# A change to a kernel

A Trainium2 kernel in raw Bass. Each change is traced through the code before it is run; then its result is given, and at the end why.

## The inputs

The reference program's inputs, by name, type and shape:

~~~text
x: float32 [128, 32, 512]
cond_128: float32 [128, 128]
fside_S_0: float32 [32]
L0_cond_weight: float32 [32, 8, 9]
L0_cond_c_weight: float32 [32, 128]
L0_ffn_base_W: float32 [512, 512]
L0_ffn_base_b: float32 [512]
L0_ffn_router_W: float32 [15, 512]
L0_ffn_router_b: float32 [15]
L0_ffn_A: float32 [8, 16, 512]
L0_ffn_B: float32 [8, 512, 16]
L0_ffn_expert_map: int32 [15]
~~~

## The kernel

This version passes the check below. Parts that the changes do not touch are left out, as marked.

~~~python
from contextlib import ExitStack
import concourse.bass as bass
from concourse import mybir
F32 = mybir.dt.float32
BF16 = mybir.dt.bfloat16
F32R = mybir.dt.float32r
I32 = mybir.dt.int32
ALU = mybir.AluOpType
ACT = mybir.ActivationFunctionType
AX_X = mybir.AxisListType.X
P = 128
N, C, L = 128, 32, 512
TAPS, GROUPS, PAD = 9, 4, 4
E, R = 8, 16
ROUTES = 2 * E - 1
TOP = E
LORA_SCALE = 32.0 / 16.0
LOWEST = -3.0e38
CG = C // GROUPS
BP = P // CG
Q = P // CG
TILES = N * C // P
BLK = L // BP
BLKI = BLK + 1
MK = BLK // 2
EDGE = P // 2
START = 4
RUNS = BP // 4
HR = E * R
FRONT = HR + ROUTES + 1
WIDE = FRONT + L
BANK = 512
HALF = L // 2
XRING = 4
URING = 4
UNROLL = 4
WARM_UP, WARM_BETWEEN = 9, 3
W_OWN, W_REACH = (0, 2, 4, 6), (1, 3, 5, 7)
W_SUM, W_QUARTERS = (8, 9, 11, 12), (10, 13)
W_ALL = 14
W_PIECES = (slice(0, 2), slice(2, 4), slice(4, 8), slice(8, 11), slice(11, 14))
def build(nc, x_first, x_units, x_edges, x_rows, conv_w, cond, wide_w, up_w, biases, expert_map, out):
    ctx = ExitStack()
    with ctx:
        def sb(name, shape, dt=F32):
            return ctx.enter_context(nc.sbuf_tensor(name, shape, dt))
        def pb(name, shape):
            return ctx.enter_context(nc.psum_tensor(name, shape, F32))
        def sem(name):
            return ctx.enter_context(nc.semaphore(name))
        conv_sb = sb("conv_sb", [P, W_ALL, P])
        conv_hi = sb("conv_hi", [P, W_ALL, P], F32R)
        conv_lo = sb("conv_lo", [P, W_ALL, P], F32R)
        cond_in_sb = sb("cond_in_sb", [P, N + C + GROUPS])
        cond_t_sb = cond_in_sb[:, 0:N]
        cond_w_in_sb = cond_in_sb[:, N:N + C].rearrange("p (g o) -> p g o", g=GROUPS)
        conv_b_sb = cond_in_sb[:, N + C:]
        cond_w_sb = sb("cond_w_sb", [P, GROUPS, BP, CG])
        cond_sb = sb("cond_sb", [P, GROUPS, N])
        wide_sb = sb("wide_sb", [P, RUNS, WIDE])
        wide_hi = sb("wide_hi", [P, RUNS, WIDE], F32R)
        wide_lo = sb("wide_lo", [P, RUNS, WIDE], F32R)
        biases_sb = sb("biases_sb", [P, L + ROUTES])
        base_b_sb = biases_sb[:, 0:L]
        router_b_sb = biases_sb[:, L:]
        up_sb = sb("up_sb", [P, L])
        up_hi = sb("up_hi", [P, L], F32R)
        up_lo = sb("up_lo", [P, L], F32R)
        map_i = sb("map_i", [P, ROUTES], I32)
        map_f = sb("map_f", [P, ROUTES])
# ... lines 71 to 86 left out
        y_hi = [sb(f"y_hi{i}", [P, RUNS, P], F32R) for i in range(2)]
        y_lo = [sb(f"y_lo{i}", [P, RUNS, P], F32R) for i in range(2)]
        logits = [sb(f"logits{i}", [P, ROUTES]) for i in range(2)]
        minus_best = [sb(f"minus_best{i}", [P, 1]) for i in range(2)]
        top = [sb(f"top{i}", [P, TOP]) for i in range(2)]
        exps = [sb(f"exps{i}", [P, ROUTES]) for i in range(2)]
        total = [sb(f"total{i}", [P, 1]) for i in range(2)]
        inv = [sb(f"inv{i}", [P, 1]) for i in range(2)]
# ... lines 95 to 108 left out
        cond_ps = hwt_bank[:, :].rearrange("p (g n) -> p g n", g=GROUPS)
        conv_w_in = [sem(f"conv_w_in{i}") for i in range(len(W_PIECES))]
        cond_in = sem("cond_in")
        cond_w_ready = sem("cond_w_ready")
        wide_in = [sem(f"wide_in{i}") for i in range(RUNS)]
        up_in = sem("up_in")
        biases_in = sem("biases_in")
        map_in = sem("map_in")
        zeros_ready = sem("zeros_ready")
        conv_hi_ready = sem("conv_hi_ready")
        conv_lo_first = sem("conv_lo_first")
        conv_lo_ready = sem("conv_lo_ready")
        x_loaded = [sem(f"x_loaded{i}") for i in range(START)]
        x_hi_ready = sem("x_hi_ready")
        x_lo_first = sem("x_lo_first")
        x_lo_ready = sem("x_lo_ready")
        cond_summed = sem("cond_summed")
        cond_biased = sem("cond_biased")
# ... lines 127 to 130 left out
        map_ready = sem("map_ready")
# ... lines 132 to 147 left out
        conv_done = sem("conv_done")
        y_rows_ready = sem("y_rows_ready")
        y_ready = sem("y_ready")
        y_hi_ready = sem("y_hi_ready")
        y_lo_first = sem("y_lo_first")
        y_lo_ready = sem("y_lo_ready")
        front_done = sem("front_done")
        linear_done = sem("linear_done")
        logits_ready = sem("logits_ready")
        top_ready = sem("top_ready")
        best_ready = sem("best_ready")
        exps_ready = sem("exps_ready")
        inv_ready = sem("inv_ready")
# ... lines 161 to 171 left out
        def steps_of(eng, step):
            for t in range(UNROLL):
                step(t, t, t // 2, t // 4)
            with eng.Fori(1, TILES // UNROLL - 2) as group:
                for k in range(UNROLL):
                    step(group * UNROLL + k, k, group * (UNROLL // 2) + k // 2, group)
            for t in range(TILES - 2 * UNROLL, TILES + 1):
                step(t, t % UNROLL, t // 2, t // 4)
        def from_tile(t, least):
            return not isinstance(t, int) or t >= least
        def up_to_tile(t, most):
            return not isinstance(t, int) or t <= most
        def x_low(ops, i, ready):
            ops.tensor_tensor(x_lo[i][:, :, :], x_in[i][:, :, :], x_hi[i][:, :, :].bitcast(F32),
                              ALU.subtract).then_inc(ready, 1)
# ... lines 187 to 190 left out
        def sums_of(t, k):
            if isinstance(t, int) and t >= TILES - 2:
                return conv_banks[:, :, :] if t == TILES - 2 else wide_ps[0][:, :, :]
            return wide_ps[k % 2][:, :, :]
# ... lines 195 to 200 left out
        def rest_of(t, k):
            return sums_of(t, k)[:, 0, FRONT + HALF:FRONT + HALF + ROUTES]
        def weight_of(t, k):
            return sums_of(t, k)[:, 0, FRONT + HALF + 2 * E:FRONT + HALF + 2 * E + ROUTES]
        block = ctx.enter_context(nc.Block())
        @block.sync
        def _(sync):
            def load_wide(r):
                sync.dma_start(wide_sb[:, r, :], wide_w[:, r, :]).then_inc(wide_in[r], 16)
            def load_x(i):
                sync.dma_start(x_in[i][:, :, :], x_first[i]).then_inc(x_loaded[i], 16)
            def load_conv(piece):
                own = W_PIECES[piece]
                sync.dma_start(conv_sb[:, own, :], conv_w[:, own, :])\
                    .then_inc(conv_w_in[piece], 16)
            def load_terms(t, i):
                sync.dma_start(terms[i][:, :, :, :], x_units[t - START])\
                    .then_inc(terms_loaded[i], 16)
            def load_edges(p, j):
                sync.dma_start(edges[j][:, :, :, :], x_edges[p - START // 2])\
                    .then_inc(edges_loaded[j], 16)
# ... lines 222 to 230 left out
            load_x(2)
            sync.wait_ge(wide_in[1], 16)
            load_x(3)
            load_terms(START, 0)
            sync.dma_start(biases_sb[:, :], biases.partition_broadcast(P)).then_inc(biases_in, 16)
            sync.wait_ge(wide_in[3], 16)
            load_conv(3)
            load_edges(START // 2, 0)
            load_terms(START + 1, 1)
            sync.dma_start(up_sb[:, :], up_w).then_inc(up_in, 16)
            sync.wait_ge(x_loaded[3], 16)
            sync.dma_start(xr[0][:, :], x_rows[0]).then_inc(xr_loaded[0], 16)
            load_terms(START + 2, 2)
            load_edges(START // 2 + 1, 1)
            sync.dma_start(xr[1][:, :], x_rows[1]).then_inc(xr_loaded[1], 16)
            load_conv(4)
            load_terms(START + 3, 3)
            def step(t, k, p, q):
                if from_tile(t, 2):
                    sync.wait_ge(out_added, t - 1)
                    sync.dma_start(out[t - 2], xr[(k - 2) % XRING][:, :])\
                        .then_inc(stored[(k - 2) % XRING], 16)
                if from_tile(t, 1) and up_to_tile(t, TILES - 2):
                    i = (k + 1) % XRING
                    if from_tile(t, 3):
                        sync.wait_ge(stored[i], (t - 3 - i) * 4 + 16)
                    sync.dma_start(xr[i][:, :], x_rows[t + 1]).then_inc(xr_loaded[i], 16)
                if up_to_tile(t, TILES - 9):
                    sync.wait_ge(terms_lo_ready, t + 1)
                    load_terms(t + 8, k % URING)
                    if k % 2 == 0:
                        sync.wait_ge(edge_lo_ready, p + 1)
                        load_edges(p + 4, k // 2)
# ... lines 264 to 268 left out
            for i in range(XRING):
                sync.wait_ge(stored[i], 16 * (TILES // XRING + (1 if i == last else 0)))
        @block.scalar
        def _(act):
            for piece in range(2):
                own = W_PIECES[piece]
                act.dma_start(conv_sb[:, own, :], conv_w[:, own, :]).then_inc(conv_w_in[piece], 16)
            act.wait_ge(zeros_ready, 1)
            nc.scalar.activation(zero_exp[:, :], zeros[:, 0:1], ACT.Exp)
            act.dma_start(cond_in_sb[:, :], cond).then_inc(cond_in, 16)
            act.dma_start(map_i[:, :], expert_map.partition_broadcast(P)).then_inc(map_in, 16)
            def conv_high(piece):
                own = W_PIECES[piece]
                act.wait_ge(conv_w_in[piece], 16)
                nc.scalar.activation(conv_hi[:, own, :], conv_sb[:, own, :], ACT.Copy)\
                    .then_inc(conv_hi_ready, 1)
            def x_high(i):
                act.wait_ge(x_loaded[i], 16)
                nc.scalar.activation(x_hi[i][:, :, :], x_in[i][:, :, :], ACT.Copy)\
                    .then_inc(x_hi_ready, 1)
            def wide_high(runs):
                for r in runs:
                    act.wait_ge(wide_in[r], 16)
                    nc.scalar.activation(wide_hi[:, r, :], wide_sb[:, r, :], ACT.Copy)\
                        .then_inc(wide_hi_ready, 1)
            def exponentials(t, k):
                act.wait_ge(best_ready, t + 1)
                nc.scalar.activation(exps[k % 2][:, :], logits[k % 2][:, :], ACT.Exp,
                                     bias=minus_best[k % 2][:, 0:1],
                                     accum_out=total[k % 2][:, :]).then_inc(exps_ready, 1)
            def odd_up(t, i):
                act.wait_ge(terms_loaded[i], (t - START - i) * (16 // URING) + 16)
                if from_tile(t, START + 1):
                    act.wait_ge(differences_ready, t - START)
                nc.scalar.copy(odd_ps, terms[i][:, 1, :, :]).then_inc(odd_ready, 1)
# ... lines 304 to 315 left out
            def y_high(t, k):
                act.wait_ge(y_ready, t + 1)
                if from_tile(t, 2):
                    act.wait_ge(linear_done, t - 1)
                nc.scalar.activation(y_hi[k % 2][:, :, :], y[k % 2][:, :, :], ACT.Copy)\
                    .then_inc(y_hi_ready, 1)
            def hw_high(t, k):
                if from_tile(t, 2):
                    act.wait_ge(out_done, t - 1)
                act.wait_ge(hwt_done, t + 1)
                nc.scalar.activation(hw_hi[k % 2][:, :], hwt_of(t), ACT.Copy)\
                    .then_inc(hw_hi_ready, 1)
            conv_high(0)
            x_high(0)
            wide_high(range(1))
            conv_high(1)
            x_high(1)
            wide_high(range(1, RUNS - 1))
            y_high(0, 0)
            wide_high(range(RUNS - 1, RUNS))
            conv_high(2)
            x_high(2)
            x_high(3)
            odd_up(START, 0)
            y_high(1, 1)
            exponentials(0, 0)
            terms_high(START, 0)
            conv_high(3)
            edge_high(START // 2, 0)
            act.wait_ge(up_in, 16)
            nc.scalar.activation(up_hi[:, :], up_sb[:, :], ACT.Copy, scale=LORA_SCALE)\
                .then_inc(up_hi_ready, 1)
            def step(t, k, p, q):
                if from_tile(t, 1) and up_to_tile(t, TILES - 2):
                    y_high(t + 1, k + 1)
                if isinstance(t, int) and t == TILES - 1:
                    exponentials(t, k)
                    hw_high(t - 1, k - 1)
                    return
                if from_tile(t, 1):
                    hw_high(t - 1, k - 1)
                if from_tile(t, 1) and up_to_tile(t, TILES - 1):
                    exponentials(t, k)
                if from_tile(t, 1) and up_to_tile(t, TILES - 5):
                    terms_high(t + 4, k)
                    if k % 2 == 0:
                        edge_high(p + 2, k // 2)
                if up_to_tile(t, TILES - 6):
                    odd_up(t + 5, (k + 1) % URING)
                if isinstance(t, int) and t == 1:
                    conv_high(4)
# ... lines 367 to 371 left out
        def _(pool):
# ... lines 373 to 382 left out
            def conv_low_later(piece):
                pool.wait_ge(conv_hi_ready, piece + 1)
                conv_low(nc.gpsimd, piece, conv_lo_ready)
            def x_low_later(i):
                pool.wait_ge(x_hi_ready, i + 1)
                x_low(nc.gpsimd, i, x_lo_ready)
            conv_low_later(1)
            x_low_later(1)
            pool.wait_ge(map_in, 16)
            nc.gpsimd.tensor_copy(map_f[:, :], map_i[:, :]).then_inc(map_ready, 1)
            conv_low_later(2)
            x_low_later(2)
            x_low_later(3)
            def bias_rows(t, k):
                pool.wait_ge(xr_loaded[k], (t - k) * 4 + 16)
                nc.gpsimd.tensor_tensor(xr[k][:, :], xr[k][:, :], base_b_sb[:, :], ALU.add)\
                    .then_inc(xr_biased, 1)
            def terms_low(t, i):
                pool.wait_ge(terms_hi_ready, t - START + 1)
                nc.gpsimd.tensor_tensor(terms_lo[i % 2][:, :, :, :], terms[i][:, :, :, :],
                                        terms_hi[i % 2][:, :, :, :].bitcast(F32), ALU.subtract)\
                    .then_inc(terms_lo_ready, 1)
            def edge(p, j):
                pool.wait_ge(edges_loaded[j], (p - START // 2 - j) * 8 + 16)
                nc.gpsimd.tensor_tensor(edges[j][:, 0, :, :], edges[j][:, 0, :, :],
                                        edges[j][:, 1, :, :], ALU.subtract).then_inc(edge_ready, 1)
            def edge_low(p, j):
                pool.wait_ge(edge_hi_ready, p - START // 2 + 1)
                nc.gpsimd.tensor_tensor(edge_lo[:, :, :], edges[j][:, 0, :, :],
                                        edge_hi[:, :, :].bitcast(F32), ALU.subtract)\
                    .then_inc(edge_lo_ready, 1)
            def y_low(t, k, tiles=1):
                pool.wait_ge(y_hi_ready, t + 1)
                nc.gpsimd.tensor_tensor(y_lo[k % 2][:, :, :], y[k % 2][:, :, :],
                                        y_hi[k % 2][:, :, :].bitcast(F32), ALU.subtract)\
                    .then_inc(y_lo_ready, tiles)
            y_low(1, 1, 2)
            edge(START // 2, 0)
            conv_low_later(3)
            def step(t, k, p, q):
                if isinstance(t, int) and t == 0:
                    terms_low(t + 4, k)
                    edge_low(p + 2, k // 2)
                    pool.wait_ge(biases_in, 16)
                    bias_rows(t, k)
                    return
                if isinstance(t, int) and t == 1:
                    y_low(t + 1, k + 1)
                    bias_rows(t, k)
                else:
                    if up_to_tile(t, TILES - 1):
                        bias_rows(t, k)
                    if up_to_tile(t, TILES - 2):
                        y_low(t + 1, k + 1)
                if up_to_tile(t, TILES - 5):
                    terms_low(t + 4, k)
                    if k % 2 == 0:
                        edge_low(p + 2, k // 2)
                    elif up_to_tile(t, TILES - 7):
                        edge(p + 3, 1 - k // 2)
                if isinstance(t, int) and t == 1:
                    conv_low_later(4)
            steps_of(pool, step)
        @block.tensor
        def _(pe):
            def keep_warm(bank, count):
                for n in range(count):
                    nc.tensor.matmul(bank, zeros[:, 0:P], zeros[:, :], start=True, stop=True)
            X_HIGH, X_W_REST, X_REST = (conv_hi, x_hi), (conv_lo, x_hi), (conv_hi, x_lo)
            def conv_first(t, products=(X_HIGH, X_W_REST, X_REST)):
                for w, a in products:
                    for j, blocks in ((W_OWN[t], t % 2), (W_REACH[t], 1 - t % 2)):
                        mm = nc.tensor.matmul(first_ps[:, t % 2, :, :], w[:, j, :],
                                              a[t][:, :, blocks:blocks + BLK],
                                              start=w is conv_hi and a is x_hi and j == W_OWN[t],
                                              stop=a is x_lo and j == W_REACH[t])
                return mm
            def conv_first_late(t):
                pe.wait_ge(x_lo_ready, t)
                pe.wait_ge(conv_lo_ready, 2)
                pe.wait_ge(y_rows_ready, t - 1)
                conv_first(t).then_inc(conv_done, 1)
            def conv(t, g, p):
                h = g % 2
                pe.wait_ge(terms_lo_ready, t - START + 1)
# ... lines 468 to 483 left out
            FRONT_BANK, NEXT_BANK = 0, 1
            HIGH, W_REST, Y_REST = (y_hi, wide_hi), (y_hi, wide_lo), (y_lo, wide_hi)
            def linear(t, k, runs, banks=(FRONT_BANK, NEXT_BANK),
                       products=(HIGH, W_REST, Y_REST), last=(RUNS - 1, Y_REST)):
                for r in runs:
                    for product in products:
                        a, w = product
                        for b in banks:
                            columns = (0, FRONT + HALF) if b == FRONT_BANK else (FRONT + HALF, WIDE)
                            mm = nc.tensor.matmul(
                                sums_of(t, k)[:, b, 0:columns[1] - columns[0]], a[k % 2][:, r, :],
                                w[:, r, columns[0]:columns[1]],
                                start=r == 0 and product is HIGH,
                                stop=r == last[0] and product is last[1])
                return mm
            def cond_sums(groups):
                for g in groups:
                    mm = nc.tensor.matmul(cond_ps[:, g, :],
                                          cond_w_sb[:, g, :, :].rearrange("p r o -> p (r o)"),
                                          cond_t_sb[:, :], start=True, stop=True)
                mm.then_inc(cond_summed, 1)
# ... lines 505 to 529 left out
            for t in range(2):
# ... lines 531 to 540 left out
                else:
                    pe.wait_ge(conv_lo_ready, 1)
                    conv_first(t, (X_W_REST,))
                    pe.wait_ge(x_lo_ready, 1)
                conv_first(t, (X_REST,)).then_inc(conv_done, 1)
            pe.wait_ge(cond_biased, 1)
            cond_sums(range(2, GROUPS))
            keep_warm(wide_ps[1][:, 1, :], WARM_BETWEEN)
            def first_step():
                runs = range(RUNS)
                pe.wait_ge(y_hi_ready, 1)
                for r in runs:
                    pe.wait_ge(wide_hi_ready, r + 1)
                    linear(0, 0, (r,), products=(HIGH,))
                for r in runs[:RUNS // 2]:
                    pe.wait_ge(wide_lo_ready, r + 1)
                    linear(0, 0, (r,), products=(W_REST,))
                pe.wait_ge(y_lo_first, 1)
                linear(0, 0, runs, products=(Y_REST,), last=(RUNS - 1, W_REST))
                pe.wait_ge(wide_lo_ready, RUNS)
                for bank, done in ((FRONT_BANK, front_done), (NEXT_BANK, linear_done)):
                    linear(0, 0, runs[RUNS // 2:], (bank,), (W_REST,), (RUNS - 1, W_REST))\
                        .then_inc(done, 1)
                conv_first_late(2)
                conv_first_late(3)
            def last_steps(t, k):
                if t == TILES - 2:
                    pe.wait_ge(y_lo_ready, t + 1)
                    pe.wait_ge(y_rows_ready, TILES)
                    linear(t, k, range(RUNS), (FRONT_BANK,)).then_inc(front_done, 1)
                    turn_hw(t - 1, k - 1)
                    linear(t, k, range(2), (NEXT_BANK,))
                    pe.wait_ge(y_lo_ready, t + 2)
                    pe.wait_ge(out_added, t - 1)
                    linear(t + 1, k + 1, range(RUNS), (FRONT_BANK,)).then_inc(front_done, 1)
                    up(t - 1, k - 1)
                    linear(t, k, range(2, RUNS), (NEXT_BANK,)).then_inc(linear_done, 1)
                elif t == TILES - 1:
                    turn_hw(t - 1, k - 1)
                    linear(t, k, range(RUNS), (NEXT_BANK,)).then_inc(linear_done, 1)
                    turn_hw(t, k)
                    up(t - 1, k - 1)
                else:
                    up(t - 1, k - 1, ((FRONT_BANK,), (NEXT_BANK,)))
            def step(t, k, p, q):
                runs = range(RUNS)
                if isinstance(t, int) and t >= TILES - 2:
                    return last_steps(t, k)
                if isinstance(t, int) and t == 0:
                    first_step()
                else:
                    pe.wait_ge(y_lo_ready, t + 1)
                    if from_tile(t, 2):
                        pe.wait_ge(out_added, t - 1)
                    linear(t, k, runs, (FRONT_BANK,)).then_inc(front_done, 1)
                    turn_hw(t - 1, k - 1)
                    linear(t, k, runs[:3], (NEXT_BANK,))
                    up(t - 1, k - 1)
                    linear(t, k, runs[3:], (NEXT_BANK,)).then_inc(linear_done, 1)
                if from_tile(t, 1) and up_to_tile(t, TILES - 4):
                    conv(t + 3, (k + 3) % GROUPS, p + 2)
            steps_of(pe, step)
        @block.vector
        def _(dve):
            def add_out(t, k):
                dve.wait_ge(xr_biased, t + 1)
                dve.wait_ge(out_done, t + 1)
                rows = xr[k][:, :].rearrange("p (b n) -> p b n", b=2)
                nc.vector.tensor_tensor(rows, linear_sums(t, k), rows, ALU.add)\
                    .then_inc(out_added, 1)
            def condition_first(t):
                dve.wait_ge(conv_done, t + 1)
                c = cond_sb[:, t, 0:Q]
                nc.vector.tensor_tensor(
                    y_rows[t % 2][:, :, :, :],
                    first_ps[:, t % 2, :, :].rearrange("p n (k a) -> p n a k", a=2),
                    c.unsqueeze(2).unsqueeze(3).to_broadcast([P, Q, 2, MK]), ALU.add)\
                    .then_inc(y_rows_ready, 1)
            def condition(t, g, q):
                h = g % 2
                shared, other = 1 - h, h
                rows = y_rows[h]
                reached = slice(EDGE, P) if h == 0 else slice(0, EDGE)
                dve.wait_ge(conv_done, t + 1)
                c = cond_sb[:, g, bass.ds(q * Q, Q)]
                nc.vector.tensor_tensor(rows[:, :, shared, :], conv_ps[:, h, 0, :, :],
                                        c.unsqueeze(2).to_broadcast([P, Q, MK]), ALU.add)\
                    .then_inc(common_ready, 1)
                dve.wait_ge(common_ready, t - START + 1)
                nc.vector.tensor_tensor(rows[:, :, other, :], conv_ps[:, h, 1, :, :],
                                        rows[:, :, shared, :], ALU.add).then_inc(own_ready, 1)
                dve.wait_ge(own_ready, t - START + 1)
                nc.vector.tensor_tensor(rows[reached, :, shared, :], edge_ps[reached],
                                        rows[reached, :, shared, :], ALU.add)\
                    .then_inc(y_rows_ready, 1)
            def difference(t, i):
                dve.wait_ge(odd_ready, t - START + 1)
                nc.vector.tensor_tensor(terms[i][:, 0, :, :], terms[i][:, 0, :, :], odd_ps,
                                        ALU.subtract).then_inc(differences_ready, 1)
            def choose(t, k):
                i = k % 2
                dve.wait_ge(front_done, t + 1)
                nc.vector.tensor_tensor(logits[i][:, :], sums_of(t, k)[:, 0, HR:HR + ROUTES],
                                        router_b_sb[:, :], ALU.add).then_inc(logits_ready, 1)
                dve.wait_ge(logits_ready, t + 1)
                nc.vector.tensor_reduce(minus_best[i][:, :], logits[i][:, :], AX_X, ALU.max,
                                        negate=True).then_inc(best_ready, 1)
                nc.vector.max(top[i][:, :], logits[i][:, :]).then_inc(top_ready, 1)
            def mark(t, k):
                i = k % 2
                if not from_tile(t, 1):
                    dve.wait_ge(top_ready, 1)
                nc.vector.match_replace(rest_of(t, k), top[i][:, :], logits[i][:, :], LOWEST)\
                    .then_inc(rest_ready, 1)
            def weigh(t, k):
                i = k % 2
                dve.wait_ge(exps_ready, t + 1)
                nc.vector.reciprocal(inv[i][:, :], total[i][:, :]).then_inc(inv_ready, 1)
                dve.wait_ge(rest_ready, t + 1)
                nc.vector.scalar_tensor_tensor(out=weight_of(t, k), in0=rest_of(t, k),
                                               scalar=LOWEST, in1=exps[i][:, :],
                                               op0=ALU.is_equal, op1=ALU.mult)\
                    .then_inc(weight_ready, 1)
                dve.wait_ge(weight_ready, t + 1)
                nc.vector.tensor_tensor(spread[i][:, :, :], is_expert[:, :, :],
                                        weight_of(t, k).unsqueeze(1).to_broadcast([P, E, ROUTES]),
                                        ALU.mult).then_inc(spread_ready, 1)
                dve.wait_ge(spread_ready, t + 1)
                nc.vector.tensor_reduce(expert_w[i][:, :], spread[i][:, :, :], AX_X, ALU.add)\
                    .then_inc(expert_w_ready, 1)
                if from_tile(t, 2):
                    dve.wait_ge(hwt_done, t - 1)
                dve.wait_ge(inv_ready, t + 1)
                dve.wait_ge(expert_w_ready, t + 1)
                nc.vector.scalar_tensor_tensor(
                    out=hw[i][:, :].rearrange("p (e r) -> p e r", e=E),
                    in0=sums_of(t, k)[:, 0, 0:HR].rearrange("p (e r) -> p e r", e=E),
                    scalar=inv[i][:, 0:1],
                    in1=expert_w[i][:, :].unsqueeze(2).to_broadcast([P, E, R]),
                    op0=ALU.mult, op1=ALU.mult).then_inc(hw_ready, 1)
            def turn(t, k):
                dve.wait_ge(y_rows_ready, t + 1)
                if from_tile(t, 2):
                    dve.wait_ge(y_lo_ready, t - 1)
                nc.vector.transpose(
                    y[k % 2][:, :, :].rearrange("p r (n o) -> p n r o", n=Q),
                    y_rows[k % 2][:, :, :, :].rearrange("p n a k -> p n (a k)"))\
                    .then_inc(y_ready, 1)
            def hw_low(t, k):
                if from_tile(t, 1) and up_to_tile(t, TILES - 2):
                    dve.wait_ge(top_ready, t + 2)
                dve.wait_ge(hw_hi_ready, t + 1)
                if from_tile(t, 2):
                    dve.wait_ge(out_done, t - 1)
                nc.vector.tensor_tensor(hw_lo[k % 2][:, :], hwt_of(t),
                                        hw_hi[k % 2][:, :].bitcast(F32), ALU.subtract)\
                    .then_inc(hw_lo_ready, 1)
# ... lines 698 to 701 left out
            def wide_low(r):
                dve.wait_ge(wide_hi_ready, r + 1)
                nc.vector.tensor_tensor(wide_lo[:, r, :], wide_sb[:, r, :],
                                        wide_hi[:, r, :].bitcast(F32), ALU.subtract)\
                    .then_inc(wide_lo_ready, 1)
            def bias_condition(n):
                groups = slice(2 * n, 2 * n + 2)
                dve.wait_ge(cond_summed, n + 1)
                nc.vector.tensor_tensor(
                    cond_sb[:, groups, :], cond_ps[:, groups, :],
                    conv_b_sb[:, groups].unsqueeze(2).to_broadcast([P, 2, N]), ALU.add)\
                    .then_inc(cond_biased, 1)
                dve.wait_ge(cond_biased, n + 1)
            wide_low(0)
            dve.wait_ge(map_ready, 1)
            for e in range(E):
                nc.vector.tensor_scalar(is_expert[:, e, :], map_f[:, :], float(e), None,
                                        ALU.is_equal).then_inc(is_expert_ready, 1)
            bias_condition(0)
            condition_first(0)
            turn(0, 0)
            wide_low(1)
            dve.wait_ge(y_hi_ready, 1)
            nc.vector.tensor_tensor(y_lo[0][:, :, :], y[0][:, :, :],
                                    y_hi[0][:, :, :].bitcast(F32), ALU.subtract)\
                .then_inc(y_lo_first, 1)
            wide_low(2)
            wide_low(3)
            condition_first(1)
            turn(1, 1)
            bias_condition(1)
            difference(START, 0)
            dve.wait_ge(biases_in, 16)
            choose(0, 0)
            mark(0, 0)
            dve.wait_ge(is_expert_ready, E)
            weigh(0, 0)
            def step(t, k, p, q):
                if isinstance(t, int) and t < START - 2:
                    condition_first(t + 2)
                elif up_to_tile(t, TILES - 3):
                    condition(t + 2, (k + 2) % GROUPS, q + (k + 2) // GROUPS)
                if up_to_tile(t, TILES - 3):
                    turn(t + 2, k + 2)
                if isinstance(t, int) and t == 0:
                    dve.wait_ge(up_hi_ready, 1)
                    nc.vector.scalar_tensor_tensor(out=up_lo[:, :], in0=up_sb[:, :],
                                                   scalar=LORA_SCALE,
                                                   in1=up_hi[:, :].bitcast(F32), op0=ALU.mult,
                                                   op1=ALU.subtract).then_inc(up_lo_ready, 1)
                    return hw_low(0, 0)
                if isinstance(t, int) and t == 1:
                    add_out(0, 0)
                if up_to_tile(t, TILES - 5):
                    difference(t + 4, k)
                if up_to_tile(t, TILES - 1):
                    choose(t, k)
                if isinstance(t, int) and t == TILES - 1:
                    add_out(t - 2, (k - 2) % UNROLL)
                    dve.wait_ge(top_ready, t + 1)
                    mark(t, k)
                    weigh(t, k)
                    hw_low(t - 1, k - 1)
                    return
                if from_tile(t, 2):
                    hw_low(t - 1, k - 1)
                if isinstance(t, int) and t == 1:
                    dve.wait_ge(top_ready, t + 1)
                if up_to_tile(t, TILES - 1):
                    mark(t, k)
                    weigh(t, k)
                if from_tile(t, 2) and up_to_tile(t, TILES - 3):
                    add_out(t - 1, (k - 1) % UNROLL)
            steps_of(dve, step)
            add_out(TILES - 2, (TILES - 2) % UNROLL)
            dve.wait_ge(xr_biased, TILES)
# ... lines 778 to 782 left out
def kernel(x, cond_128, fside_S_0, L0_cond_weight, L0_cond_c_weight, L0_ffn_base_W, L0_ffn_base_b,
# ... lines 784 to 826 left out
    given = {
# ... lines 828 to 830 left out
        "x_rows": x.reshape(N // Q, Q, GROUPS, CG, L).transpose(0, 2, 1, 3, 4).reshape(TILES, P, L),
        "conv_w": conv.reshape(W_ALL, P, P).transpose(1, 0, 2),
        "cond": np.concatenate([np.asarray(cond_128).T, np.asarray(L0_cond_c_weight).T,
                                np.tile(np.asarray(fside_S_0).reshape(GROUPS, CG).T, (BP, 1))],
                               axis=1),
        "wide_w": np.concatenate(columns, axis=2),
        "up_w": np.asarray(L0_ffn_B).transpose(0, 2, 1).reshape(E * R, L),
        "biases": np.concatenate([L0_ffn_base_b, L0_ffn_router_b]),
        "expert_map": L0_ffn_expert_map,
    }
    nc = bacc.Bacc("TRN2", target_bir_lowering=False, num_devices=1)
    arrays, args = {}, []
    for name, a in given.items():
        a = np.ascontiguousarray(a)
        arrays[name] = a
        args.append(nc.dram_tensor(name, a.shape, mybir.dt.from_np(a.dtype),
                                   kind="ExternalInput").ap())
    out = nc.dram_tensor("out", (TILES, P, L), F32, kind="ExternalOutput").ap()
# ... lines 849 to 853 left out
~~~

## The check

Each version is built for the chip and then run in the instruction-level simulator with its race detector on. The run must end, and the outputs must be finite and agree with the reference within bounds. A version can fail by a data race, a semaphore race, a deadlock, NaN or inf, wrong values, a read of memory that it has not written, or a refusal by the build. The simulator fills memory that was never written with NaN and refuses most reads of bytes that still belong to an earlier tile.

## Change 1, to the kernel above

~~~diff
--- before.py
+++ after.py
@@ -34,12 +34,12 @@
 XRING = 4
 URING = 4
 UNROLL = 4
-WARM_UP, WARM_BETWEEN = 9, 3
+WARM_UP, WARM_BETWEEN = 9, 2
 W_OWN, W_REACH = (0, 2, 4, 6), (1, 3, 5, 7)
 W_SUM, W_QUARTERS = (8, 9, 11, 12), (10, 13)
 W_ALL = 14
 W_PIECES = (slice(0, 2), slice(2, 4), slice(4, 8), slice(8, 11), slice(11, 14))
-def build(nc, x_first, x_units, x_edges, x_rows, conv_w, cond, wide_w, up_w, biases, expert_map, out):
+def build(nc, x_first, x_units, x_edges, x_rows, conv_w, cond, wide_w, up_w, base_b, expert_map, out):
     ctx = ExitStack()
     with ctx:
         def sb(name, shape, dt=F32):
@@ -51,18 +51,17 @@
         conv_sb = sb("conv_sb", [P, W_ALL, P])
         conv_hi = sb("conv_hi", [P, W_ALL, P], F32R)
         conv_lo = sb("conv_lo", [P, W_ALL, P], F32R)
-        cond_in_sb = sb("cond_in_sb", [P, N + C + GROUPS])
+        cond_in_sb = sb("cond_in_sb", [P, N + C + GROUPS + ROUTES])
         cond_t_sb = cond_in_sb[:, 0:N]
         cond_w_in_sb = cond_in_sb[:, N:N + C].rearrange("p (g o) -> p g o", g=GROUPS)
-        conv_b_sb = cond_in_sb[:, N + C:]
+        conv_b_sb = cond_in_sb[:, N + C:N + C + GROUPS]
+        router_b_sb = cond_in_sb[:, N + C + GROUPS:]
         cond_w_sb = sb("cond_w_sb", [P, GROUPS, BP, CG])
         cond_sb = sb("cond_sb", [P, GROUPS, N])
         wide_sb = sb("wide_sb", [P, RUNS, WIDE])
         wide_hi = sb("wide_hi", [P, RUNS, WIDE], F32R)
         wide_lo = sb("wide_lo", [P, RUNS, WIDE], F32R)
-        biases_sb = sb("biases_sb", [P, L + ROUTES])
-        base_b_sb = biases_sb[:, 0:L]
-        router_b_sb = biases_sb[:, L:]
+        base_b_sb = sb("base_b_sb", [P, L])
         up_sb = sb("up_sb", [P, L])
         up_hi = sb("up_hi", [P, L], F32R)
         up_lo = sb("up_lo", [P, L], F32R)
@@ -112,7 +111,7 @@
         cond_w_ready = sem("cond_w_ready")
         wide_in = [sem(f"wide_in{i}") for i in range(RUNS)]
         up_in = sem("up_in")
-        biases_in = sem("biases_in")
+        base_b_in = sem("base_b_in")
         map_in = sem("map_in")
         zeros_ready = sem("zeros_ready")
         conv_hi_ready = sem("conv_hi_ready")
@@ -232,12 +231,12 @@
             sync.wait_ge(wide_in[1], 16)
             load_x(3)
             load_terms(START, 0)
-            sync.dma_start(biases_sb[:, :], biases.partition_broadcast(P)).then_inc(biases_in, 16)
             sync.wait_ge(wide_in[3], 16)
             load_conv(3)
             load_edges(START // 2, 0)
             load_terms(START + 1, 1)
             sync.dma_start(up_sb[:, :], up_w).then_inc(up_in, 16)
+            sync.dma_start(base_b_sb[:, :], base_b.partition_broadcast(P)).then_inc(base_b_in, 16)
             sync.wait_ge(x_loaded[3], 16)
             sync.dma_start(xr[0][:, :], x_rows[0]).then_inc(xr_loaded[0], 16)
             load_terms(START + 2, 2)
@@ -270,12 +269,14 @@
                 sync.wait_ge(stored[i], 16 * (TILES // XRING + (1 if i == last else 0)))
         @block.scalar
         def _(act):
-            for piece in range(2):
+            def load_conv(piece):
                 own = W_PIECES[piece]
                 act.dma_start(conv_sb[:, own, :], conv_w[:, own, :]).then_inc(conv_w_in[piece], 16)
+            load_conv(0)
+            act.dma_start(cond_in_sb[:, :], cond).then_inc(cond_in, 16)
+            load_conv(1)
             act.wait_ge(zeros_ready, 1)
             nc.scalar.activation(zero_exp[:, :], zeros[:, 0:1], ACT.Exp)
-            act.dma_start(cond_in_sb[:, :], cond).then_inc(cond_in, 16)
             act.dma_start(map_i[:, :], expert_map.partition_broadcast(P)).then_inc(map_in, 16)
             def conv_high(piece):
                 own = W_PIECES[piece]
@@ -291,7 +292,15 @@
                     act.wait_ge(wide_in[r], 16)
                     nc.scalar.activation(wide_hi[:, r, :], wide_sb[:, r, :], ACT.Copy)\
                         .then_inc(wide_hi_ready, 1)
+            def bias_condition(n):
+                act.wait_ge(cond_summed, n + 1)
+                for g in range(2 * n, 2 * n + 2):
+                    nc.scalar.activation(cond_sb[:, g, :], cond_ps[:, g, :], ACT.Identity,
+                                         bias=conv_b_sb[:, g:g + 1]).then_inc(cond_biased, 1)
             def exponentials(t, k):
+                act.wait_ge(top_ready, t + 1)
+                nc.scalar.activation(minus_best[k % 2][:, :], top[k % 2][:, 0:1], ACT.Copy,
+                                     scale=-1.0).then_inc(best_ready, 1)
                 act.wait_ge(best_ready, t + 1)
                 nc.scalar.activation(exps[k % 2][:, :], logits[k % 2][:, :], ACT.Exp,
                                      bias=minus_best[k % 2][:, 0:1],
@@ -330,12 +339,14 @@
             wide_high(range(1))
             conv_high(1)
             x_high(1)
-            wide_high(range(1, RUNS - 1))
+            bias_condition(0)
+            wide_high(range(1, 2))
             y_high(0, 0)
-            wide_high(range(RUNS - 1, RUNS))
+            wide_high(range(2, RUNS))
             conv_high(2)
             x_high(2)
             x_high(3)
+            bias_condition(1)
             odd_up(START, 0)
             y_high(1, 1)
             exponentials(0, 0)
@@ -346,13 +357,15 @@
             nc.scalar.activation(up_hi[:, :], up_sb[:, :], ACT.Copy, scale=LORA_SCALE)\
                 .then_inc(up_hi_ready, 1)
             def step(t, k, p, q):
+                if isinstance(t, int) and t == 1:
+                    hw_high(0, 0)
                 if from_tile(t, 1) and up_to_tile(t, TILES - 2):
                     y_high(t + 1, k + 1)
                 if isinstance(t, int) and t == TILES - 1:
                     exponentials(t, k)
                     hw_high(t - 1, k - 1)
                     return
-                if from_tile(t, 1):
+                if from_tile(t, 2):
                     hw_high(t - 1, k - 1)
                 if from_tile(t, 1) and up_to_tile(t, TILES - 1):
                     exponentials(t, k)
@@ -388,8 +401,6 @@
                 x_low(nc.gpsimd, i, x_lo_ready)
             conv_low_later(1)
             x_low_later(1)
-            pool.wait_ge(map_in, 16)
-            nc.gpsimd.tensor_copy(map_f[:, :], map_i[:, :]).then_inc(map_ready, 1)
             conv_low_later(2)
             x_low_later(2)
             x_low_later(3)
@@ -416,32 +427,33 @@
                 nc.gpsimd.tensor_tensor(y_lo[k % 2][:, :, :], y[k % 2][:, :, :],
                                         y_hi[k % 2][:, :, :].bitcast(F32), ALU.subtract)\
                     .then_inc(y_lo_ready, tiles)
-            y_low(1, 1, 2)
             edge(START // 2, 0)
             conv_low_later(3)
             def step(t, k, p, q):
                 if isinstance(t, int) and t == 0:
                     terms_low(t + 4, k)
                     edge_low(p + 2, k // 2)
-                    pool.wait_ge(biases_in, 16)
+                    y_low(t + 2, k + 2, 3)
+                    pool.wait_ge(base_b_in, 16)
                     bias_rows(t, k)
                     return
                 if isinstance(t, int) and t == 1:
+                    bias_rows(t, k)
+                    edge(p + 3, 1 - k // 2)
+                    terms_low(t + 4, k)
+                    y_low(t + 2, k + 2)
+                    conv_low_later(4)
+                    return
+                if up_to_tile(t, TILES - 1):
+                    bias_rows(t, k)
+                if from_tile(t, 3) and up_to_tile(t, TILES - 2):
                     y_low(t + 1, k + 1)
-                    bias_rows(t, k)
-                else:
-                    if up_to_tile(t, TILES - 1):
-                        bias_rows(t, k)
-                    if up_to_tile(t, TILES - 2):
-                        y_low(t + 1, k + 1)
                 if up_to_tile(t, TILES - 5):
                     terms_low(t + 4, k)
                     if k % 2 == 0:
                         edge_low(p + 2, k // 2)
                     elif up_to_tile(t, TILES - 7):
                         edge(p + 3, 1 - k // 2)
-                if isinstance(t, int) and t == 1:
-                    conv_low_later(4)
             steps_of(pool, step)
         @block.tensor
         def _(pe):
@@ -458,10 +470,14 @@
                                               stop=a is x_lo and j == W_REACH[t])
                 return mm
             def conv_first_late(t):
+                pe.wait_ge(y_rows_ready, t - 1)
+                pe.wait_ge(conv_hi_ready, 3)
+                pe.wait_ge(x_hi_ready, t + 1)
+                conv_first(t, (X_HIGH,))
+                pe.wait_ge(conv_lo_ready, 2)
+                conv_first(t, (X_W_REST,))
                 pe.wait_ge(x_lo_ready, t)
-                pe.wait_ge(conv_lo_ready, 2)
-                pe.wait_ge(y_rows_ready, t - 1)
-                conv_first(t).then_inc(conv_done, 1)
+                conv_first(t, (X_REST,)).then_inc(conv_done, 1)
             def conv(t, g, p):
                 h = g % 2
                 pe.wait_ge(terms_lo_ready, t - START + 1)
@@ -543,7 +559,7 @@
                     conv_first(t, (X_W_REST,))
                     pe.wait_ge(x_lo_ready, 1)
                 conv_first(t, (X_REST,)).then_inc(conv_done, 1)
-            pe.wait_ge(cond_biased, 1)
+            pe.wait_ge(cond_biased, 2)
             cond_sums(range(2, GROUPS))
             keep_warm(wide_ps[1][:, 1, :], WARM_BETWEEN)
             def first_step():
@@ -562,7 +578,18 @@
                     linear(0, 0, runs[RUNS // 2:], (bank,), (W_REST,), (RUNS - 1, W_REST))\
                         .then_inc(done, 1)
                 conv_first_late(2)
+            def second_step():
+                runs = range(RUNS)
+                pe.wait_ge(y_hi_ready, 2)
+                linear(1, 1, runs, (FRONT_BANK,), (HIGH,))
+                linear(1, 1, runs, (FRONT_BANK,), (W_REST,))
+                pe.wait_ge(y_lo_first, 2)
+                linear(1, 1, runs, (FRONT_BANK,), (Y_REST,)).then_inc(front_done, 1)
                 conv_first_late(3)
+                turn_hw(0, 0)
+                linear(1, 1, runs[:3], (NEXT_BANK,))
+                up(0, 0)
+                linear(1, 1, runs[3:], (NEXT_BANK,)).then_inc(linear_done, 1)
             def last_steps(t, k):
                 if t == TILES - 2:
                     pe.wait_ge(y_lo_ready, t + 1)
@@ -588,6 +615,8 @@
                     return last_steps(t, k)
                 if isinstance(t, int) and t == 0:
                     first_step()
+                elif isinstance(t, int) and t == 1:
+                    second_step()
                 else:
                     pe.wait_ge(y_lo_ready, t + 1)
                     if from_tile(t, 2):
@@ -642,25 +671,22 @@
                 dve.wait_ge(front_done, t + 1)
                 nc.vector.tensor_tensor(logits[i][:, :], sums_of(t, k)[:, 0, HR:HR + ROUTES],
                                         router_b_sb[:, :], ALU.add).then_inc(logits_ready, 1)
-                dve.wait_ge(logits_ready, t + 1)
-                nc.vector.tensor_reduce(minus_best[i][:, :], logits[i][:, :], AX_X, ALU.max,
-                                        negate=True).then_inc(best_ready, 1)
+            def best(t, k):
+                i = k % 2
                 nc.vector.max(top[i][:, :], logits[i][:, :]).then_inc(top_ready, 1)
             def mark(t, k):
                 i = k % 2
-                if not from_tile(t, 1):
-                    dve.wait_ge(top_ready, 1)
                 nc.vector.match_replace(rest_of(t, k), top[i][:, :], logits[i][:, :], LOWEST)\
                     .then_inc(rest_ready, 1)
             def weigh(t, k):
                 i = k % 2
                 dve.wait_ge(exps_ready, t + 1)
-                nc.vector.reciprocal(inv[i][:, :], total[i][:, :]).then_inc(inv_ready, 1)
                 dve.wait_ge(rest_ready, t + 1)
                 nc.vector.scalar_tensor_tensor(out=weight_of(t, k), in0=rest_of(t, k),
                                                scalar=LOWEST, in1=exps[i][:, :],
                                                op0=ALU.is_equal, op1=ALU.mult)\
                     .then_inc(weight_ready, 1)
+                nc.vector.reciprocal(inv[i][:, :], total[i][:, :]).then_inc(inv_ready, 1)
                 dve.wait_ge(weight_ready, t + 1)
                 nc.vector.tensor_tensor(spread[i][:, :, :], is_expert[:, :, :],
                                         weight_of(t, k).unsqueeze(1).to_broadcast([P, E, ROUTES]),
@@ -680,15 +706,16 @@
                     op0=ALU.mult, op1=ALU.mult).then_inc(hw_ready, 1)
             def turn(t, k):
                 dve.wait_ge(y_rows_ready, t + 1)
-                if from_tile(t, 2):
+                if isinstance(t, int) and t < 4:
+                    if t >= 2:
+                        dve.wait_ge(y_hi_ready, t - 1)
+                else:
                     dve.wait_ge(y_lo_ready, t - 1)
                 nc.vector.transpose(
                     y[k % 2][:, :, :].rearrange("p r (n o) -> p n r o", n=Q),
                     y_rows[k % 2][:, :, :, :].rearrange("p n a k -> p n (a k)"))\
                     .then_inc(y_ready, 1)
             def hw_low(t, k):
-                if from_tile(t, 1) and up_to_tile(t, TILES - 2):
-                    dve.wait_ge(top_ready, t + 2)
                 dve.wait_ge(hw_hi_ready, t + 1)
                 if from_tile(t, 2):
                     dve.wait_ge(out_done, t - 1)
@@ -704,74 +731,85 @@
                 nc.vector.tensor_tensor(wide_lo[:, r, :], wide_sb[:, r, :],
                                         wide_hi[:, r, :].bitcast(F32), ALU.subtract)\
                     .then_inc(wide_lo_ready, 1)
-            def bias_condition(n):
-                groups = slice(2 * n, 2 * n + 2)
-                dve.wait_ge(cond_summed, n + 1)
-                nc.vector.tensor_tensor(
-                    cond_sb[:, groups, :], cond_ps[:, groups, :],
-                    conv_b_sb[:, groups].unsqueeze(2).to_broadcast([P, 2, N]), ALU.add)\
-                    .then_inc(cond_biased, 1)
-                dve.wait_ge(cond_biased, n + 1)
+            def y_low(t, k):
+                dve.wait_ge(y_hi_ready, t + 1)
+                nc.vector.tensor_tensor(y_lo[k][:, :, :], y[k][:, :, :],
+                                        y_hi[k][:, :, :].bitcast(F32), ALU.subtract)\
+                    .then_inc(y_lo_first, 1)
             wide_low(0)
+            dve.wait_ge(cond_biased, 2)
+            condition_first(0)
+            turn(0, 0)
+            wide_low(1)
+            y_low(0, 0)
+            wide_low(2)
+            wide_low(3)
+            condition_first(1)
+            turn(1, 1)
+            dve.wait_ge(map_in, 16)
+            nc.vector.tensor_copy(map_f[:, :], map_i[:, :]).then_inc(map_ready, 1)
             dve.wait_ge(map_ready, 1)
             for e in range(E):
                 nc.vector.tensor_scalar(is_expert[:, e, :], map_f[:, :], float(e), None,
                                         ALU.is_equal).then_inc(is_expert_ready, 1)
-            bias_condition(0)
-            condition_first(0)
-            turn(0, 0)
-            wide_low(1)
-            dve.wait_ge(y_hi_ready, 1)
-            nc.vector.tensor_tensor(y_lo[0][:, :, :], y[0][:, :, :],
-                                    y_hi[0][:, :, :].bitcast(F32), ALU.subtract)\
-                .then_inc(y_lo_first, 1)
-            wide_low(2)
-            wide_low(3)
-            condition_first(1)
-            turn(1, 1)
-            bias_condition(1)
+            choose(0, 0)
+            dve.wait_ge(logits_ready, 1)
+            best(0, 0)
             difference(START, 0)
-            dve.wait_ge(biases_in, 16)
-            choose(0, 0)
+            dve.wait_ge(top_ready, 1)
             mark(0, 0)
+            y_low(1, 1)
             dve.wait_ge(is_expert_ready, E)
             weigh(0, 0)
+            dve.wait_ge(cond_biased, GROUPS)
             def step(t, k, p, q):
-                if isinstance(t, int) and t < START - 2:
-                    condition_first(t + 2)
-                elif up_to_tile(t, TILES - 3):
-                    condition(t + 2, (k + 2) % GROUPS, q + (k + 2) // GROUPS)
-                if up_to_tile(t, TILES - 3):
-                    turn(t + 2, k + 2)
                 if isinstance(t, int) and t == 0:
+                    condition_first(2)
+                    turn(2, 2)
+                    choose(1, 1)
+                    dve.wait_ge(logits_ready, 2)
+                    best(1, 1)
                     dve.wait_ge(up_hi_ready, 1)
                     nc.vector.scalar_tensor_tensor(out=up_lo[:, :], in0=up_sb[:, :],
                                                    scalar=LORA_SCALE,
                                                    in1=up_hi[:, :].bitcast(F32), op0=ALU.mult,
                                                    op1=ALU.subtract).then_inc(up_lo_ready, 1)
-                    return hw_low(0, 0)
+                    dve.wait_ge(top_ready, 2)
+                    mark(1, 1)
+                    hw_low(0, 0)
+                    weigh(1, 1)
+                    return
                 if isinstance(t, int) and t == 1:
                     add_out(0, 0)
-                if up_to_tile(t, TILES - 5):
-                    difference(t + 4, k)
-                if up_to_tile(t, TILES - 1):
+                    condition_first(3)
+                    turn(3, 3)
+                    difference(START + 1, 1)
+                    return
+                if up_to_tile(t, TILES - 3):
+                    condition(t + 2, (k + 2) % GROUPS, q + (k + 2) // GROUPS)
+                    turn(t + 2, k + 2)
+                if isinstance(t, int) and t == TILES - 1:
                     choose(t, k)
-                if isinstance(t, int) and t == TILES - 1:
+                    dve.wait_ge(logits_ready, t + 1)
+                    best(t, k)
                     add_out(t - 2, (k - 2) % UNROLL)
                     dve.wait_ge(top_ready, t + 1)
                     mark(t, k)
                     weigh(t, k)
                     hw_low(t - 1, k - 1)
                     return
-                if from_tile(t, 2):
+                if up_to_tile(t, TILES - 2):
+                    choose(t, k)
+                    dve.wait_ge(logits_ready, t + 1)
                     hw_low(t - 1, k - 1)
-                if isinstance(t, int) and t == 1:
+                    best(t, k)
+                    if up_to_tile(t, TILES - 5):
+                        difference(t + 4, k)
                     dve.wait_ge(top_ready, t + 1)
-                if up_to_tile(t, TILES - 1):
+                    if up_to_tile(t, TILES - 3):
+                        add_out(t - 1, (k - 1) % UNROLL)
                     mark(t, k)
                     weigh(t, k)
-                if from_tile(t, 2) and up_to_tile(t, TILES - 3):
-                    add_out(t - 1, (k - 1) % UNROLL)
             steps_of(dve, step)
             add_out(TILES - 2, (TILES - 2) % UNROLL)
             dve.wait_ge(xr_biased, TILES)
@@ -831,11 +869,12 @@
         "x_rows": x.reshape(N // Q, Q, GROUPS, CG, L).transpose(0, 2, 1, 3, 4).reshape(TILES, P, L),
         "conv_w": conv.reshape(W_ALL, P, P).transpose(1, 0, 2),
         "cond": np.concatenate([np.asarray(cond_128).T, np.asarray(L0_cond_c_weight).T,
-                                np.tile(np.asarray(fside_S_0).reshape(GROUPS, CG).T, (BP, 1))],
+                                np.tile(np.asarray(fside_S_0).reshape(GROUPS, CG).T, (BP, 1)),
+                                np.tile(np.asarray(L0_ffn_router_b), (P, 1))],
                                axis=1),
         "wide_w": np.concatenate(columns, axis=2),
         "up_w": np.asarray(L0_ffn_B).transpose(0, 2, 1).reshape(E * R, L),
-        "biases": np.concatenate([L0_ffn_base_b, L0_ffn_router_b]),
+        "base_b": np.asarray(L0_ffn_base_b),
         "expert_map": L0_ffn_expert_map,
     }
     nc = bacc.Bacc("TRN2", target_bir_lowering=False, num_devices=1)
~~~

### Trace

1. The diff, hunk by hunk.
 - `WARM_BETWEEN` 3 to 2; the argument `biases` becomes `base_b`.
 - `cond_in_sb` gains 15 columns holding `router_b_sb`; `base_b_sb` becomes its own [128, 512] tensor; the semaphore becomes `base_b_in`; its load moves after `up_sb`.
 - Scalar: load order changes; `bias_condition` arrives (reads `cond_ps`, writes `cond_sb`, two increments of `cond_biased` per call); `exponentials` now writes `minus_best`; `hw_high(0, 0)` moves.
 - GpSimd: `map_f` copy and `y_low(1, 1, 2)` go; `y_low` for tiles 2 and 3 is re-placed.
 - Tensor: `conv_first_late` is split by product; a new `second_step`.
 - Vector: `choose` is split into `choose` and `best`; `turn` waits change; `bias_condition` goes; the startup and `step` are rewritten.
 - Host: the router bias is tiled into `cond`.

2. Router bias. Does `choose` read it before it lands? Vector passes `dve.wait_ge(cond_biased, 2)`, raised by Scalar activations after `cond_summed` ≥ 1. That sum multiplies `cond_t_sb`, loaded by the same DMA as the bias. Any wait on `cond_in` before it lies in omitted lines, but `choose(0, 0)` also follows `front_done`. Width 128+32+4+15 matches the host concatenation. `bias_rows` is covered by `pool.wait_ge(base_b_in, 16)`.

3. `cond_biased` arithmetic. Call n=0 gives 1, 2; call n=1 gives 3, 4. Tensor waits for 2 before `cond_sums(range(2, GROUPS))`, so Scalar's reads of that bank have ended before it is rewritten. Vector waits for 2 before tiles 0 and 1 (groups 0 and 1) and `GROUPS` = 4 before tile 2. The counts agree. An Identity activation from PSUM with an SBUF [P, 1] bias is legal on ScalarE.

4. Startup order, hunting for a cycle. Scalar runs `conv_high(0)`, `x_high(0)`, `wide_high(0)`, `conv_high(1)`, `x_high(1)`, then needs `cond_summed` 1; both first conv tiles have their high inputs by then. Vector then does `condition_first(0)`, `turn(0, 0)`, giving `y_ready` 1; Scalar's `y_high(0, 0)` gives `y_hi_ready` 1; `y_low(0, 0)` gives `y_lo_first` 1; `first_step` gives `front_done` 1. `best(0, 0)` gives `top_ready` 1, Scalar gives `exps_ready` 1, and `weigh(0, 0)` gives `hw_ready` 1. No printed wait points backwards.

5. Tile 1. `second_step` takes `y_hi_ready` 2 and `y_lo_first` 2, raised by Vector's `y_low(1, 1)`, issued before `weigh(0, 0)`. `front_done` 2 releases `choose(1, 1)`. Vector's `hw_low(0, 0)` needs `hw_hi_ready` 1: Scalar's step 1 begins with `hw_high(0, 0)`, needing `hwt_done` 1 from `turn_hw(0, 0)`. `weigh(1, 1)` needs `exps_ready` 2, behind `y_high(2, 2)`, whose `y_ready` 3 came from `turn(2, 2)` earlier in Vector's step 0. This chain is open-ended.

6. `turn` with weaker waits. `turn(2, 2)` overwrites `y[0]`: Scalar's read has ended by `y_hi_ready` 1, and Vector's own `y_low(0, 0)` read by `y_lo_first` 1, which Tensor needed before the `front_done` 1 that Vector waited on. `turn(3, 3)` is covered likewise by `y_hi_ready` 2 and `front_done` 2.

7. `y_lo_ready`. GpSimd step 0 adds 3 for tile 2, step 1 adds 1 for tile 3 (value 4), step 2 skips through `from_tile(t, 3)`, and step 3 makes tile 4 (value 5). Tile t therefore yields t + 1, as Tensor's wait expects. `y_low(3, 3)` in GpSimd step 1 needs `y_high(3, 3)` from Scalar step 2, which needs `linear_done` 2, issued by Tensor before `conv(4)`. Scalar's `conv_high(4)` precedes it. No cycle shows; `conv`'s own waits are omitted.

8. Selection buffers. `mark` always follows a wait on `top_ready` t + 1: 1 at startup, 2 in step 0, t + 1 later. `minus_best` is written and then `best_ready` waited on. Its slot's previous reader, the exponential of t − 2, ended before `weigh(t-2)` passed `exps_ready`, and thus before `best(t)`. The reciprocal is still followed by a wait on `inv_ready`. These hold.

9. A middle trip, t = 10. Vector does `condition(12)`, `turn(12)`, `choose(10)`, `hw_low(9)`, `best(10)`, `difference(14)`, `add_out(9)`, `mark(10)`, `weigh(10)`. `hw_low(9)` needs `hw_hi_ready` 10; Scalar's `hw_high(9)` comes before `exponentials(10)`, so it does not need `best(10)`. `add_out(9)` needs `out_done` 10 from `up(9)`, which depends on `hw_low(9)`, already issued. `linear(11)` waits for `out_added` 10. It runs.

10. The last trips. `TILES` = 32, and `steps_of` ends with `range(TILES - 2 * UNROLL, TILES + 1)`, so steps 24 to 32 run, 32 included. Which step makes `hw_low` of each tile?
 - Step 0: `hw_low(0, 0)`. Step 1 returns without one, none being due.
 - Steps 2 to 30: `hw_low(t - 1, k - 1)` under `if up_to_tile(t, TILES - 2)`: tiles 1 to 29.
 - Step 31: `hw_low(t - 1, k - 1)`: tile 30, then `return`.
 - Step 32: the tests t == 0, t == 1, `up_to_tile(32, 29)`, t == 31 and `up_to_tile(32, 30)` are all false. Nothing is issued.

11. Tile 31 is therefore left over. Before the change its call stood under `if from_tile(t, 2):`, true at step 32, giving `hw_low(31, -1)` into `hw_lo[1]`. That condition is removed and the call now sits inside the block bounded by 30. Could it be issued after the loop? The printed tail is `add_out(TILES - 2, ...)` and `dve.wait_ge(xr_biased, TILES)`; the five omitted lines after it are untouched by the diff and followed a version that already made `hw_low(31)` in the loop. `hw_lo_ready` is raised only in `hw_low` in the printed code and stops at 31.

12. The consumer. Tensor's `last_steps(32, 0)` takes the `else` branch: `up(t - 1, k - 1, ((FRONT_BANK,), (NEXT_BANK,)))`, i.e. `up(31)`. The body of `up` is omitted, but it is the stage that raises `out_done`, and `hw_lo` is the low half of its float32r operand. The passing kernel must order that read after Vector's write, which `hw_lo_ready` does for tile t at t + 1. For tile 31 the value needed is 32. Scalar's `hw_high(31)` still runs and cannot supply it. Tensor then halts, the last output tile is never added, and `sync.wait_ge(stored[i], ...)` never completes for its slot.

13. Weighing. The startup and steady state close on printed lines. The lost `hw_low(31)` is certain on every schedule and leaves Tensor waiting for an increment that no instruction makes. Were there no such wait, stale `hw_lo[1]` from tile 29 would instead give a race or slightly wrong values, which is much less likely. The forecast is a hang at the tail.

Verdict before the run: it deadlocks (chance of passing: 4 in 100).

### Result

The version deadlocked.

~~~text
DeadlockException: Deadlock detected!
simulate(): machine quiescent with 15 timeline(s) still parked — deadlock:
  The program has branches, so an instruction said to be still to come may never run.
  Core 0: PE is stuck at I-1569 (Matmult, kernel.py:539): hw_lo_ready (Sem178) is 31 and must be >= 32. Everything found on this core that adds to it has run; DVE I-2180 (TensorTensor, kernel.py:722) is the last in program order.
  Core 0: DVE is stuck at I-2186 (TensorTensor, kernel.py:819): out_done (Sem179) is 31 and must be >= 32. PE I-1569 (Matmult, kernel.py:539) would add 1, but PE is stuck at it; 1 more instruction would add to it.
  Core 0: SP is stuck at I-252 (DMACopy, kernel.py:266): out_added (Sem181) is 31 and must be >= 32. DVE I-2186 (TensorTensor, kernel.py:819) would add 1, but DVE is stuck at it; 1 more instruction would add to it.
  Core 0:
~~~

## Trying a fix

Steps 10 to 12 found it: PE waits for hw_lo_ready 32, the value is 31, and the missing increment is hw_low(31). DVE's out_done and SP's out_added waits follow from it. The repair can issue that call in Vector's step 32, where it stood before.

~~~diff
--- before.py
+++ after.py
@@ -799,4 +799,6 @@
                     hw_low(t - 1, k - 1)
                     return
+                if isinstance(t, int) and t == TILES:
+                    hw_low(t - 1, k - 1)
                 if up_to_tile(t, TILES - 2):
                     choose(t, k)
~~~

Step 32 now raises hw_lo_ready to 32. Its own waits, hw_hi_ready 32 and out_done 30, come from hw_high(31) and up(29), both upstream, and the call precedes add_out(30) as in the passing version. No count is shared with another tile. The remaining risk is a wrong value in the rewritten startup that the hang kept from being reported, which the printed waits make unlikely. Chance of passing: 88 in 100.

The patched version passed the check.

The run confirms that the one missing call was the whole fault under this check; the patched version was not run on a chip. The patch cures it and gives up nothing of the change. A call of `hw_low(TILES - 1, TILES - 1)` between `steps_of(dve, step)` and `add_out(TILES - 2, ...)` would serve too. "No count is shared with another tile" is false: `hw_lo_ready` counts every tile.

## Why change 1 failed

A wait for at least a count ends only if the increments that the code issues add up to at least that count, and `hw_low` adds one per tile, so it has to be called for all `TILES` tiles. Before the change `if from_tile(t, 2):` had no upper bound, and the drain step made the last call.

A chip run (not run) would likely hang too: the debugging page of the Trainium skill lists unsatisfiable semaphore waits as a cause of hangs.

The trace in hindsight. Steps 10 and 11 decided it by counting the `hw_low` calls, and they hold.

Step 12 rested on the left-out body of `up` for the wait at 32, which the message confirms. Step 11 inferred from the unchanged, left-out tail that no later call makes up the loss; the message's last increment, DVE I-2180, confirms that. Step 7 noted `conv`'s unseen waits, and the patched version's pass shows that they close no cycle.

The result settles the alternative in step 13: the read of `hw_lo` is guarded, so no stale value was used.

To carry over. When a call moves between guards in a software-pipelined step, list the tile it serves at every step, the drain step past the last tile included, and compare the total with the largest value waited for.
